# Rebalanced filler work and start-up loads in the cross-attention pipeline, and a deferred down projection for the last unconditional expert tile

A Trainium2 kernel in Tile, reviewed for correctness before it was run.

## The reference

~~~python
import numpy as np
import jax
import jax.numpy as jnp
def _softmax(x, axis=-1):
    return jax.nn.softmax(x, axis=axis)
def _gelu(x):
    return jax.nn.gelu(x, approximate=True)
def _silu(x):
    return jax.nn.silu(x)
def _sigmoid(x):
    return jax.nn.sigmoid(x)
def _layernorm(x, axis=-1, eps=1e-05):
    m = jnp.mean(x, axis=axis, keepdims=True)
    v = jnp.var(x, axis=axis, keepdims=True)
    return (x - m) / jnp.sqrt(v + eps)
def _scatter_add(tgt, idx, src, axis=0):
    return tgt.at[idx].add(src)
def _segment_sum(src, seg, n):
    return jax.ops.segment_sum(src, seg, n)
kernel_name = 'mk_flamingo_gated_d1_seqx_r4_56dd21'
def setup_inputs(seed: int=0):
    np.random.seed(seed)
    _w = jnp.asarray
    def _rec_inputs():
        import jax
        import jax.numpy as jnp
        _rk = jax.random.key(seed)
        x = -0.0003929 + 0.9999 * jax.random.normal(jax.random.fold_in(_rk, 1), (4, 512, 256), jnp.float32)
        _lenS = 512 - jax.random.randint(jax.random.fold_in(_rk, 7), (4,), 0, max(1, 512 // 4) + 1, jnp.int32)
        _lenS2 = 1601 - jax.random.randint(jax.random.fold_in(_rk, 8), (4,), 0, max(1, 1601 // 4) + 1, jnp.int32)
        _ctx_768P = jax.random.normal(jax.random.fold_in(_rk, 11), (4, 16, 192), jnp.float32)
        _ctx_768c = jax.random.dirichlet(jax.random.fold_in(_rk, 511), 0.3 * jnp.ones((16,), jnp.float32), (4, 1601))
        _ctx_768t = jnp.einsum('bsk,bkd->bsd', _ctx_768c, _ctx_768P)
        _ctx_768t = _ctx_768t * jax.lax.rsqrt(jnp.mean(jnp.square(_ctx_768t)) + 1e-12) * 0.953939
        ctx_768 = -0.00055796 + 0.999787 * (_ctx_768t + 0.3 * jax.random.normal(jax.random.fold_in(_rk, 611), (4, 1601, 192), jnp.float32))
        _g = jax.random.normal(jax.random.fold_in(_rk, 9001), (2, 1), jnp.float32)
        _g = jnp.sign(_g) * jnp.maximum(jnp.abs(_g), 1.0) + (_g == 0) * 1.0
        g_xattn = _g[0]
        g_ffn = _g[1]
        return (x, ctx_768, g_xattn, g_ffn)
    x, ctx_768, g_xattn, g_ffn = _rec_inputs()
    def _L0_xattn_setup():
        import jax, jax.numpy as jnp
        import numpy as np
        IMAGE_DIM = 256
        TEXT_DIM = 192
        NUM_HEADS = 16
        HEAD_DIM = IMAGE_DIM // NUM_HEADS
        key = jax.random.key(seed)
        ks = jax.random.split(key, 14)
        B, N, M = (4, 1024, 128)
        s_img = 1.0 / np.sqrt(IMAGE_DIM)
        s_txt = 1.0 / np.sqrt(TEXT_DIM)
        s_ff = 1.0 / np.sqrt(2 * IMAGE_DIM)
        return {'x': jax.random.normal(ks[0], (B, N, IMAGE_DIM), jnp.float32), 'y': jax.random.normal(ks[1], (B, M, TEXT_DIM), jnp.float32), 'Wq': jax.random.normal(ks[2], (IMAGE_DIM, IMAGE_DIM), jnp.float32) * s_img, 'bq': jax.random.normal(ks[3], (IMAGE_DIM,), jnp.float32) * s_img, 'Wk': jax.random.normal(ks[4], (TEXT_DIM, IMAGE_DIM), jnp.float32) * s_txt, 'bk': jax.random.normal(ks[5], (IMAGE_DIM,), jnp.float32) * s_txt, 'Wv': jax.random.normal(ks[6], (TEXT_DIM, IMAGE_DIM), jnp.float32) * s_txt, 'bv': jax.random.normal(ks[7], (IMAGE_DIM,), jnp.float32) * s_txt, 'W1': jax.random.normal(ks[8], (IMAGE_DIM, 2 * IMAGE_DIM), jnp.float32) * s_img, 'b1': jax.random.normal(ks[9], (2 * IMAGE_DIM,), jnp.float32) * s_img, 'W2': jax.random.normal(ks[10], (2 * IMAGE_DIM, IMAGE_DIM), jnp.float32) * s_ff, 'b2': jax.random.normal(ks[11], (IMAGE_DIM,), jnp.float32) * s_ff}
    _L0_xattn_all = _L0_xattn_setup()
    _L0_xattn_in = {k: v for k, v in _L0_xattn_all.items() if k in ('Wq', 'bq', 'Wk', 'bk', 'Wv', 'bv', 'W1', 'b1', 'W2', 'b2')}
    del _L0_xattn_all
    def _L0_ffn_setup():
        import jax, jax.numpy as jnp
        import numpy as np
        B, S, H, I, E_ROUTED, TOP_K = (8, 512, 256, 512, 8, 2)
        def _expert(x, Wg, Wu, Wd):
            return jax.nn.silu(x @ Wg.T) * (x @ Wu.T) @ Wd.T
        key = jax.random.key(seed)
        ks = jax.random.split(key, 9)
        s = 0.02
        return {'x': jax.random.normal(ks[0], (B, S, H), dtype=jnp.float32), 'Wg_s': jax.random.normal(ks[1], (I, H), dtype=jnp.float32) * s, 'Wu_s': jax.random.normal(ks[2], (I, H), dtype=jnp.float32) * s, 'Wd_s': jax.random.normal(ks[3], (H, I), dtype=jnp.float32) * s, 'Wg': jax.random.normal(ks[4], (E_ROUTED, I, H), dtype=jnp.float32) * s, 'Wu': jax.random.normal(ks[5], (E_ROUTED, I, H), dtype=jnp.float32) * s, 'Wd': jax.random.normal(ks[6], (E_ROUTED, H, I), dtype=jnp.float32) * s, 'Wr': jax.random.normal(ks[7], (E_ROUTED, H), dtype=jnp.float32) * s, 'rb': jnp.zeros((E_ROUTED,), dtype=jnp.float32)}
    _L0_ffn_all = _L0_ffn_setup()
    _L0_ffn_in = {k: v for k, v in _L0_ffn_all.items() if k in ('Wg_s', 'Wu_s', 'Wd_s', 'Wg', 'Wu', 'Wd', 'Wr', 'rb')}
    del _L0_ffn_all
    return {'x': x, 'ctx_768': ctx_768, 'g_xattn': g_xattn, 'g_ffn': g_ffn, 'L0_xattn_Wq': _L0_xattn_in['Wq'], 'L0_xattn_bq': _L0_xattn_in['bq'], 'L0_xattn_Wk': _L0_xattn_in['Wk'], 'L0_xattn_bk': _L0_xattn_in['bk'], 'L0_xattn_Wv': _L0_xattn_in['Wv'], 'L0_xattn_bv': _L0_xattn_in['bv'], 'L0_xattn_W1': _L0_xattn_in['W1'], 'L0_xattn_b1': _L0_xattn_in['b1'], 'L0_xattn_W2': _L0_xattn_in['W2'], 'L0_xattn_b2': _L0_xattn_in['b2'], 'L0_ffn_Wg_s': _L0_ffn_in['Wg_s'], 'L0_ffn_Wu_s': _L0_ffn_in['Wu_s'], 'L0_ffn_Wd_s': _L0_ffn_in['Wd_s'], 'L0_ffn_Wg': _L0_ffn_in['Wg'], 'L0_ffn_Wu': _L0_ffn_in['Wu'], 'L0_ffn_Wd': _L0_ffn_in['Wd'], 'L0_ffn_Wr': _L0_ffn_in['Wr'], 'L0_ffn_rb': _L0_ffn_in['rb']}
def reference(x, ctx_768, g_xattn, g_ffn, L0_xattn_Wq, L0_xattn_bq, L0_xattn_Wk, L0_xattn_bk, L0_xattn_Wv, L0_xattn_bv, L0_xattn_W1, L0_xattn_b1, L0_xattn_W2, L0_xattn_b2, L0_ffn_Wg_s, L0_ffn_Wu_s, L0_ffn_Wd_s, L0_ffn_Wg, L0_ffn_Wu, L0_ffn_Wd, L0_ffn_Wr, L0_ffn_rb):
    import jax
    import jax.numpy as jnp
    def _L0_xattn_ref(x, y, Wq, bq, Wk, bk, Wv, bv, W1, b1, W2, b2):
        import jax, jax.numpy as jnp
        import numpy as np
        IMAGE_DIM = 256
        TEXT_DIM = 192
        NUM_HEADS = 16
        HEAD_DIM = IMAGE_DIM // NUM_HEADS
        B, N, _ = x.shape
        M = y.shape[1]
        q = (x @ Wq + bq).reshape(B, N, NUM_HEADS, HEAD_DIM)
        k = (y @ Wk + bk).reshape(B, M, NUM_HEADS, HEAD_DIM)
        v = (y @ Wv + bv).reshape(B, M, NUM_HEADS, HEAD_DIM)
        scale = 1.0 / np.sqrt(HEAD_DIM)
        scores = jnp.einsum('bnhd,bmhd->bhnm', q, k) * scale
        attn = jax.nn.softmax(scores, axis=-1)
        out = jnp.einsum('bhnm,bmhd->bnhd', attn, v).reshape(B, N, IMAGE_DIM)
        h = jax.nn.relu(out @ W1 + b1)
        return h @ W2 + b2
    def _L0_ffn_ref(x, Wg_s, Wu_s, Wd_s, Wg, Wu, Wd, Wr, rb):
        import jax, jax.numpy as jnp
        import numpy as np
        B, S, H, I, E_ROUTED, TOP_K = (8, 512, 256, 512, 8, 2)
        def _expert(x, Wg, Wu, Wd):
            return jax.nn.silu(x @ Wg.T) * (x @ Wu.T) @ Wd.T
        shared = _expert(x, Wg_s, Wu_s, Wd_s)
        logits = jnp.einsum('bsh,eh->bse', x, Wr) + rb
        probs = jax.nn.sigmoid(logits)
        scores, idx = jax.lax.top_k(probs, TOP_K)
        cw = (jax.nn.one_hot(idx, E_ROUTED, dtype=x.dtype) * scores[..., None]).sum(-2)
        out = shared
        for e in range(E_ROUTED):
            out = out + cw[..., e:e + 1] * _expert(x, Wg[e], Wu[e], Wd[e])
        return out
    x = x + jnp.tanh(g_xattn[0]) * _L0_xattn_ref(_layernorm(x, axis=-1), ctx_768, L0_xattn_Wq, L0_xattn_bq, L0_xattn_Wk, L0_xattn_bk, L0_xattn_Wv, L0_xattn_bv, L0_xattn_W1, L0_xattn_b1, L0_xattn_W2, L0_xattn_b2)
    x = x + jnp.tanh(g_ffn[0]) * _L0_ffn_ref(_layernorm(x, axis=-1), L0_ffn_Wg_s, L0_ffn_Wu_s, L0_ffn_Wd_s, L0_ffn_Wg, L0_ffn_Wu, L0_ffn_Wd, L0_ffn_Wr, L0_ffn_rb)
    return x
_drawn_inputs = setup_inputs
def setup_inputs(seed=0):
    import zlib
    import numpy as np
    out = dict(_drawn_inputs(seed))
    spreads = {'L0_ffn_rb': (0.0, 0.8)}
    factors = {'L0_xattn_bq': 8.0,
     'L0_xattn_bk': 64.0,
     'L0_ffn_Wg': 3.174,
     'L0_ffn_Wu': 3.135,
     'L0_ffn_Wd': 3.135,
     'L0_ffn_Wr': 3.669,
     'L0_ffn_Wg_s': 3.177,
     'L0_ffn_Wu_s': 2.908,
     'L0_ffn_Wd_s': 2.914}
    for name, (base, spread) in spreads.items():
        noise = np.random.default_rng([zlib.crc32(name.encode()), seed]).standard_normal(out[name].shape)
        drawn = base * np.exp(spread * noise) if base else spread * noise
        out[name] = jnp.asarray(drawn.astype(out[name].dtype))
    for name, factor in factors.items():
        out[name] = (out[name] * factor).astype(out[name].dtype)
    return out
~~~

## The kernel before

This version passed the check below.

Parts that the change does not touch are left out, as marked.

~~~python
from contextlib import ExitStack
import concourse.bass as bass
import concourse.tile as tile
from concourse import mybir
from concourse.masks import make_identity, make_upper_triangular
from concourse._compat import with_exitstack
FP = mybir.dt.float32
AF = mybir.ActivationFunctionType
ALU = mybir.AluOpType
AX = mybir.AxisListType
PSUM = bass.MemoryType.PSUM
P = 128
EPS = 1e-5
HD = 16
HS = 32
HPG = P // HS
TOP = 2
I32 = mybir.dt.int32
U32 = mybir.dt.uint32
BF = mybir.dt.bfloat16
@with_exitstack
def kernel_body(
# ... lines 23 to 25 left out
    ctxT: bass.AP,
    gates: bass.AP,
    wq: bass.AP,
    bq: bass.AP,
    wk: bass.AP,
    bk: bass.AP,
    wv: bass.AP,
    bv: bass.AP,
    w1: bass.AP,
    b1: bass.AP,
# ... lines 36 to 45 left out
):
    nc = tc.nc
    B, D, M = ctxT.shape
    NT, H = x.shape
    S = NT // B
    NTB = S // P
    G = wq.shape[1] // P
    NG = B * G
    NH = G * HPG
    KC = D // 2
    NKT = -(-M // P)
    NCH = 4
    CH = -(-M // NCH)
    chunks = [(c * CH, min(CH, M - c * CH)) for c in range(NCH)]
    NW = M // S
    assert S == NTB * P and NW * S < M and M - NW * S <= P and NTB * NW + 1 == NKT
    ktiles = [(t * P, min(P, M - t * P)) for t in range(NKT)]
    NE = wgT.shape[0]
    NR = NE - 1
    I = wgT.shape[2]
    NI = I // P
    NF = w1.shape[1] // P
    SCALE = 1.0 / HD**0.5
    const = ctx.enter_context(tc.tile_pool(name="const", bufs=1))
    resid = ctx.enter_context(tc.tile_pool(name="resid", bufs=1))
    ident = const.tile([P, P], FP, name="ident")
    make_identity(nc, ident)
    xs = []
    for b in range(B):
        xb = resid.tile([P, NTB, H], FP, name=f"xb{b}")
        xs.append(xb)
    def load_x(b, parts=1):
        n = NTB // parts
        for k in range(parts):
            r = b * S + k * n * P
            nc.sync.dma_start(
                out=xs[b][:, k * n : (k + 1) * n, :],
                in_=x[r : r + n * P, :].rearrange("(t p) h -> p t h", p=P),
            )
    x2T = resid.tile([P, 2, NT], FP, name="x2T")
    TILES = (TOP * NT + NR * (P - 1)) // P
# ... lines 87 to 89 left out
    lgt = resid.tile([P, NT // P, NR], FP, name="lgt")
# ... lines 91 to 101 left out
    gt = const.tile([P, 2], FP, name="gt")
    bq_t = const.tile([P, G], FP, name="bq_t")
    b1_t = const.tile([P, NF], FP, name="b1_t")
    rb_t = const.tile([P, NR], FP, name="rb_t")
    ord_t = const.tile([P, NR], FP, name="ord_t")
    wr_t = const.tile([P, 2, NR], FP, name="wr_t")
    w_sh = resid.tile([P, 6, I], FP, name="w_sh")
    last = ExitStack()
    p2 = last.enter_context(tc.tile_pool(name="p2", bufs=2))
    p1 = last.enter_context(tc.tile_pool(name="p1", bufs=1))
    w1_t = p1.tile([P, 2, NF * P], FP, name="w1_t")
    w2_t = p1.tile([P, NF, H], FP, name="w2_t")
    b2_t = p1.tile([P, H], FP, name="b2_t")
    xattn = ExitStack()
    sp2 = xattn.enter_context(tc.tile_pool(name="sp2", bufs=2, side="right"))
    sp1 = xattn.enter_context(tc.tile_pool(name="sp1", bufs=1, side="right"))
    esp = xattn.enter_context(tc.tile_pool(name="esp", bufs=10, side="right"))
    wq_t = sp1.tile([P, 2, G * P], FP, name="wq_t")
    wq_d = sp1.tile([P, 2, NH * HD], FP, name="wq_d")
    bq_d = sp1.tile([P, 2], FP, name="bq_d")
    bk_d = sp1.tile([P, 2], FP, name="bk_d")
    wk_t = sp1.tile([KC, 2, NH * HD], FP, name="wk_t")
    wv_t = sp1.tile([KC + 1, 2, G * P], FP, name="wv_t")
    ps_ms = ctx.enter_context(tc.tile_pool(name="ps_ms", bufs=1, space=PSUM))
    ps_av = ctx.enter_context(tc.tile_pool(name="ps_av", bufs=1, space=PSUM))
    ps_sc = xattn.enter_context(tc.tile_pool(name="ps_sc", bufs=3, space=PSUM))
    ps_mx = xattn.enter_context(tc.tile_pool(name="ps_mx", bufs=3, space=PSUM))
    ctx_t = sp1.tile([KC + 1, 2, M], FP, name="ctx_t")
    nc.vector.memset(ctx_t[KC : KC + 1, 1, :], 1.0)
    ks = [sp1.tile([P, M], FP, name=f"ks_{n}") for n in range(3)]
    qs = [sp1.tile([P, S], FP, name=f"qs_{n}") for n in range(2)]
    vs = [sp1.tile([P, NH, HS], FP, name=f"vs_{n}") for n in range(NKT + 2)]
    neg = sp1.tile([P, NTB, HPG, HS], FP, name="neg")
    nc.gpsimd.memset(ks[0][:, :S], 1.0)
    nc.gpsimd.memset(ks[0][:, S:], 1.0)
    for t in ks[1:]:
        nc.gpsimd.memset(t, 1.0)
    nc.gpsimd.memset(neg, 0.0)
    for n, t in enumerate(vs):
        engine = nc.gpsimd if n % 2 else nc.vector
        engine.memset(t[:, :, HD:], 1.0)
    def load_ctx(b, parts=((0, M),)):
        for o, n in parts:
            nc.sync.dma_start(
                out=ctx_t[:KC, :, o : o + n],
                in_=ctxT[b].rearrange("(c p) m -> p c m", p=KC)[:, :, o : o + n],
            )
    wk_slots = p1.tile([P, NF, S], FP, tag="hid", name="wk_slots")[:KC, :2, :]
    def without_gaps(dst, src, queue):
        for n in range(2):
            queue.dma_start(
                out=dst[n * HPG * HD : (n + 1) * HPG * HD, :],
                in_=src.rearrange("(j r) (h g) -> g j r h", r=HS, g=2)[n, :, :HD, :],
            )
    def first_loads():
        nc.scalar.dma_start(out=wk_slots, in_=wk.rearrange("(c p) n -> p c n", p=KC))
        load_x(0, 2)
        load_ctx(0, chunks[:2])
        nc.sync.dma_start(out=wq_t, in_=wq.rearrange("(c p) n -> p c n", p=P))
        load_ctx(0, chunks[2:])
        without_gaps(bk_d, bk, nc.scalar)
        nc.scalar.dma_start(out=bq_t, in_=bq)
        nc.scalar.dma_start(out=gt, in_=gates.partition_broadcast(P))
        nc.scalar.dma_start(
            out=wv_t[KC : KC + 1, 1, :], in_=bv.rearrange("(o n) -> o n", o=1)
        )
        nc.sync.dma_start(out=wv_t[:KC], in_=wv.rearrange("(c p) n -> p c n", p=KC))
    def other_loads():
        without_gaps(bq_d, bq, nc.sync)
        for b in range(1, B):
            load_x(b)
        for h in range(NH):
            nc.sync.dma_start(
# ... lines 175 to 178 left out
        nc.sync.dma_start(out=w2_t, in_=w2.rearrange("(c p) n -> p c n", p=P))
        nc.sync.dma_start(out=b2_t, in_=b2.partition_broadcast(P))
        nc.sync.dma_start(out=rb_t, in_=rb.partition_broadcast(P))
        nc.sync.dma_start(out=ord_t, in_=order.partition_broadcast(P))
        nc.sync.dma_start(out=wr_t, in_=wrT.rearrange("(c p) e -> p c e", p=P))
    tg = const.tile([P, 2], FP, name="tg")
    def ln_stats(mv, t, src):
        st = p2.tile([P, 6], FP, tag="bnst")
        nc.vector.bn_stats(st, src)
        nc.vector.bn_aggr(mv[:, t, :], st)
    mv1 = const.tile([P, NT // P, 2], FP, name="mv1")
    rstd1 = const.tile([P, NT // P], FP, name="rstd1")
    mv2 = const.tile([P, NT // P, 2], FP, name="mv2")
    rstd2 = const.tile([P, NT // P], FP, name="rstd2")
# ... lines 193 to 195 left out
    def side():
        if sides:
            sides.append(sides.pop(0))
            pool, tag = sides[0]
            return pool.tile([P, S], FP, tag=tag, name=tag)
        return ps_ms.tile([P, S], FP, tag="ms", name="ms")
    def rows(b):
        return slice(b * NTB, (b + 1) * NTB)
    def stats1(b, t):
        ln_stats(mv1, b * NTB + t, xs[b][:, t, :])
    def rstd_of(b, mv, rstd, engine):
        var = p2.tile([P, NTB], FP, tag="var")
        nc.vector.tensor_scalar(var, mv[:, rows(b), 1], EPS, None, ALU.add)
        first = p2.tile([P, NTB], I32, tag="first")
# ... lines 210 to 213 left out
        for n in range(3):
            sq = p2.tile([P, NTB], FP, tag="sq")
            engine.tensor_tensor(sq, y, y, ALU.mult)
            engine.tensor_tensor(sq, sq, var, ALU.mult)
            to = rstd[:, rows(b)]
            if engine is nc.vector:
                engine.scalar_tensor_tensor(to, sq, 1.5, y, ALU.add, ALU.mult)
            else:
                engine.tensor_scalar(sq, sq, 1.5, None, ALU.add)
                engine.tensor_tensor(to, y, sq, ALU.mult)
            y = to
    xn = {}
    def apply(b, mv, rstd, engine):
        xn[b] = p2.tile([P, NTB, H], FP, tag="xn", name=f"xn_{b}")
# ... lines 228 to 237 left out
    def turned(b, c, dst, ps):
        ps = side() if ps is None else ps
        for t in range(NTB):
            nc.tensor.transpose(
                ps[:, t * P : (t + 1) * P], xn[b][:, t, c * P : (c + 1) * P], ident
            )
        nc.scalar.copy(dst, ps)
    def make_xnT(b, c, ps=None):
        if c == 0:
            xnT[b] = sp1.tile([P, 2, S], FP, tag="xnT", name=f"xnT_{b}")
        turned(b, c, xnT[b][:, c, :], ps)
    def half_of(h):
        return slice(0, S) if h is None else slice(h * S // 2, (h + 1) * S // 2)
    def home_of(i):
        qT[i] = qs[i % 2]
        mxs[i] = sp2.tile([P, NTB, HPG, NCH], FP, tag="mxs", name=f"mxs_{i}")
    def first_q(i, ps=None):
        home_of(i)
        ps = side() if ps is None else ps
        for c in range(2):
            nc.tensor.matmul(
                ps,
                lhsT=wq_t[:, c, i * P : (i + 1) * P],
                rhs=xnT[0][:, c, :],
                start=(c == 0),
                stop=(c == 1),
            )
        nc.scalar.activation(qT[i], ps, AF.Identity, bias=bq_t[:, i : i + 1])
    def make_q(b, h2, h):
        ps = side()
        n = half_of(h)
        for c in range(2):
            nc.tensor.matmul(
                ps[:, n],
                lhsT=wq_d[:, c, h2 * P : (h2 + 1) * P],
                rhs=xnT[b][:, c, n],
                start=(c == 0),
                stop=(c == 1),
            )
        if not h:
            qd[b, h2] = sp1.tile([P, S], FP, tag="qd", name=f"qd_{b}_{h2}")
        nc.scalar.activation(
            qd[b, h2][:, n], ps[:, n], AF.Identity, bias=bq_d[:, h2 : h2 + 1]
        )
    def spread_q(i):
        b, g = divmod(i, G)
        home_of(i)
        for j in range(HPG):
            r = (g % 2 * HPG + j) * HD
            nc.sync.dma_start(
                out=qT[i][j * HS : j * HS + HD, :], in_=qd[b, g // 2][r : r + HD, :]
            )
    def make_k(b, h2, part, ps=None):
        if part == 0:
            kd[b, h2] = sp1.tile([P, M], FP, tag="kd", bufs=2, name=f"kd_{b}_{h2}")
        o, n = chunks[part]
        ps = side() if ps is None else ps
        for c in range(2):
            nc.tensor.matmul(
                ps[:, :n],
                lhsT=wk_t[:, c, h2 * P : (h2 + 1) * P],
                rhs=ctx_t[:KC, c, o : o + n],
                start=(c == 0),
                stop=(c == 1),
            )
        nc.scalar.activation(
            kd[b, h2][:, o : o + n], ps[:, :n], AF.Identity, bias=bk_d[:, h2 : h2 + 1]
        )
    def spread(i, queues=(nc.sync,), part=slice(0, M)):
        b, g = divmod(i, G)
        for j in range(HPG):
            r = (g % 2 * HPG + j) * HD
            queues[j % len(queues)].dma_start(
                out=ks[i % 3][j * HS : j * HS + HD, part], in_=kd[b, g // 2][r : r + HD, part]
            )
    def v_of(b, kt):
        return vs[(b * NKT + kt) % (NKT + 2)]
    def make_v(b, kt):
        o, n = ktiles[kt]
        ps = side()
        heads = wv_t.rearrange("p c (h d) -> p c h d", d=HS)
        for c in range(2):
            r = slice(0, KC + c)
            nc.tensor.matmul(
                ps[:n, : NH * HD],
# ... lines 323 to 326 left out
            )
        nc.scalar.copy(
            v_of(b, kt)[:n, :, :HD],
            ps[:n, : NH * HD].rearrange("p (h d) -> p h d", d=HD),
        )
    def slot_of(j):
        return slice(j * HS, (j + 1) * HS)
    REST = M - NW * S
    def maximum(i, u, j, ps, n=0):
        last = u == NTB * NW
        qb, c = (n, NW) if last else divmod(u, NW)
        nc.tensor.matmul(
            ps[:, n * REST : (n + 1) * REST] if last else ps,
            lhsT=qT[i][slot_of(j), qb * P : (qb + 1) * P],
            rhs=ks[i % 3][slot_of(j), c * S : min(c * S + S, M)],
            start=True,
            stop=True,
        )
    def reduce_max(i, u, j, ps):
        if u < NTB * NW:
            qb, c = divmod(u, NW)
            nc.vector.tensor_reduce(mxs[i][:, qb, j, c : c + 1], ps, AX.X, ALU.max)
        else:
            nc.vector.tensor_reduce(
                mxs[i][:, :, j, NW : NW + 1].rearrange("p t o -> p (t o)"),
# ... lines 352 to 355 left out
    def run(burst):
        made = []
        for first, then, at, j, pool, tag in burst:
            made.append(pool.tile([P, S], FP, tag=tag, name=tag))
            first(*at, j, made[-1])
        for n in range(1, NTB):
            for (first, then, at, j, pool, tag), ps in zip(burst, made):
                if first is maximum and at[1] == NTB * NW:
                    first(*at, j, ps, n)
        return [lambda b=b, ps=ps: b[1](*b[2], b[3], ps) for b, ps in zip(burst, made)]
    def negate(i):
# ... lines 367 to 374 left out
    def turn_neg(i):
        negT[i] = side()
        for t in range(NTB):
            nc.tensor.transpose(
                negT[i][:, t * P : (t + 1) * P],
                neg[:, t].rearrange("p j d -> p (j d)"),
                ident,
            )
    def qA_add(i):
        qA[i] = sp2.tile([P, S], FP, tag="qA", name=f"qA_{i}")
        nc.vector.tensor_tensor(qA[i], qT[i], negT[i], ALU.add)
    def score(i, kt, j, ps):
        o, n = ktiles[kt]
        r = slot_of(j)
# ... lines 389 to 392 left out
    def exponent(i, kt, j, ps):
        n = ktiles[kt][1]
        es[(i * NKT + kt) % 2, j] = esp.tile([P, S], FP, tag="es", name="es")
        nc.scalar.activation(es[(i * NKT + kt) % 2, j][:n], ps[:n], AF.Exp, scale=SCALE)
    av = {}
    def add_values(i, kt, h=None):
        b, g = divmod(i, G)
        if kt == 0:
            av[i] = ps_av.tile([P, S], FP, tag="av", name=f"av_{i}")
# ... lines 402 to 411 left out
        if kt == NKT - 1 and h != 0:
            avs[i] = p2.tile([P, S], FP, tag="avs", name=f"avs_{i}")
            nc.vector.tensor_copy(avs[i], av[i])
    def collect(i):
        b, g = divmod(i, G)
        if g % 2 == 0:
            oR[b] = p1.tile([P, S], FP, tag="oR", name=f"oR_{i}")
            oS[b] = p1.tile([P, S], FP, tag="oS", name=f"oS_{i}")
# ... lines 420 to 424 left out
    LOTS = 8
    def divide(b, h2, t):
        if h2 == t == 0:
            oT[b] = p1.tile([P, 2, S], FP, tag="oT", name=f"oT_{b}")
# ... lines 429 to 431 left out
    def normalize(i):
        b, g = divmod(i, G)
        if g == 2:
            toks[b] = p1.tile([P, NTB, P], FP, tag="oS", name=f"toks_{b}")
# ... lines 436 to 441 left out
        rec = p2.tile([P, NTB, HPG, 1], FP, tag="rec")
# ... lines 443 to 454 left out
    def make_oT(b):
        ps = side()
        for t in range(NTB):
            nc.tensor.transpose(ps[:, t * P : (t + 1) * P], toks[b][:, t, :], ident)
        nc.scalar.copy(oT[b][:, 1, :], ps)
    def mlp_in(b, f, h=None):
        if f == 0 and not h:
            hid[b] = p1.tile([P, NF, S], FP, tag="hid", name=f"hid_{b}")
        ps = side()
        n = half_of(h)
        for c in range(2):
            nc.tensor.matmul(
# ... lines 467 to 473 left out
    def mlp_out(b, t, h=None):
        ps = side()
        n = slice(0, H) if h is None else slice(h * H // 2, (h + 1) * H // 2)
        for f in range(NF):
            nc.tensor.matmul(
                ps[:, n],
                lhsT=hid[b][:, f, t * P : (t + 1) * P],
                rhs=w2_t[:, f, n],
                start=(f == 0),
                stop=(f == NF - 1),
            )
        if not h:
            ys[b, t] = p2.tile([P, H], FP, tag="y", name=f"y_{b}_{t}")
        nc.vector.tensor_tensor(ys[b, t][:, n], ps[:, n], b2_t[:, n], ALU.add)
    def residual(b, t):
        xt = xs[b][:, t, :]
        nc.vector.scalar_tensor_tensor(xt, ys[b, t], tg[:, 0:1], xt, ALU.mult, ALU.add)
        ln_stats(mv2, b * NTB + t, xt)
    def route(b, part):
        if part == 0:
            nc.sync.dma_start(
                out=rows_x[b * S : (b + 1) * S, :].rearrange("(t p) h -> p t h", p=P),
                in_=xn[b],
            )
        if part < 2:
            turned(b, part, x2T[:, part, b * S : (b + 1) * S], None)
            return
        ts = range(NTB // 2 * (part - 2), NTB // 2 * (part - 1))
        ps = side().rearrange("p (t e) -> p t e", t=NTB)[:, : len(ts), :NR]
        for n, t in enumerate(ts):
            tt = b * NTB + t
            for c in range(2):
                nc.tensor.matmul(
                    ps[:, n, :],
                    lhsT=x2T[:, c, tt * P : (tt + 1) * P],
                    rhs=wr_t[:, c, :],
                    start=(c == 0),
# ... lines 511 to 518 left out
    LAST = NG * NKT - 1
    late = {s: [] for s in range(-2, LAST + 1)}
    large = set()
    def put(where, i, kt, work, *args):
        if where is late and work not in (spread, spread_q, collect, divide, load_ctx, load_expert, stats1, rstd_of, apply, residual):
            large.add(i * NKT + kt)
        where[i * NKT + kt].append(lambda: work(*args))
    def put_all(i, kts, pieces):
        for kt, piece in zip(kts, pieces, strict=True):
            put(late, i, kt, *piece)
    for b in range(B):
        i = b * G
        nb = b + 1 if b + 1 < B else None
        for g in range(G):
            if i + g:
                put(late, i + g, *((1, normalize) if i + g == NG - 1 else (0, collect)), i + g - 1)
        if b:
            put_all(i, range(NCH), [(make_k, b, 1, part) for part in range(NCH)])
            put(late, i, NCH - 1, spread, i + 2)
            put_all(i, range(2, 2 + LOTS), [(divide, b - 1, 1, t) for t in range(LOTS)])
        put_all(i, (4, 5), [(make_q, b, 1, h) for h in range(2)])
        put(late, i, 5, spread_q, i + 2)
        put(late, i + 1, 0, spread, i + 3)
        put(late, i + 1, 2, spread_q, i + 3)
        if b:
            mlp = [(mlp_in, b - 1, n % NF, n // NF) for n in range(2 * NF)]
            put_all(i, (7, 8, 9, 10, 12), mlp[: NF + 1])
            put_all(i + 1, (0, 1, 2), mlp[NF + 1 :])
            for n in range(2 * NTB):
                put(late, i + 1, 3 + n, mlp_out, b - 1, n // 2, n % 2)
                if n % 2:
                    put(late, i + 1, 4 + n, residual, b - 1, n // 2)
            put(late, i + 1, 11, rstd_of, b - 1, mv2, rstd2, nc.gpsimd)
            put(late, i + 1, 11, apply, b - 1, mv2, rstd2, nc.gpsimd)
            put_all(i + 2, (8, 9, 10, 12), [(route, b - 1, n) for n in range(4)])
        put_all(i + 2, range(2, 2 + LOTS), [(divide, b, 0, t) for t in range(LOTS)])
        if nb:
            put(late, i, 4, load_ctx, nb)
            for t in range(NTB):
                put(late, i, 6 + t, stats1, nb, t)
            put(late, i + 1, 3, rstd_of, nb, mv1, rstd1, nc.gpsimd)
            put(late, i + 1, 3, apply, nb, mv1, rstd1, nc.gpsimd)
            if not b:
                put(late, i + 1, 8, load_expert, 0, w_sh)
            put_all(i + 2, range(NCH), [(make_k, nb, 0, part) for part in range(NCH)])
            put(late, i + 2, NCH - 1, spread, i + 4)
            put_all(i + 2, (4, 5), [(make_xnT, nb, c) for c in range(2)])
            put_all(i + 2, (6, 7), [(make_q, nb, 0, h) for h in range(2)])
            put(late, i + 2, 7, spread_q, i + 4)
            put(late, i + 3, 0, spread, i + 5)
            put(late, i + 3, 2, spread_q, i + 5)
            vals = [(make_v, nb, kt) for kt in range(NKT)]
            put_all(i + 1, (12,), vals[:1])
            put_all(i + 3, [kt for kt in range(NKT) if kt != NKT - 2], vals[1:])
    for n, kt in enumerate(range(NKT - NCH - 1, NKT)):
        put(late, 0, n - 2, make_v, 0, kt)
    def step(s):
        scores = divmod(s + 1, NKT) if 0 <= s + 1 <= LAST else None
        mi, u = divmod(s + 2, NKT)
        maxima = (mi + 1, u) if mi + 1 < NG else None
        turning = u == 0 and mi < NG
        halves = maxima and s > 0 and s % NKT and s not in large
        if turning:
            negate(mi)
        for half in range(2):
            burst = []
            for n in range(2):
                if scores and not maxima and not half:
                    burst.append((score, exponent, scores, 2 * n, ps_sc, "sc"))
                    burst.append((score, exponent, scores, 2 * n + 1, ps_mx, "mx"))
                if scores and maxima:
                    burst.append((score, exponent, scores, 2 * half + n, ps_sc, "sc"))
                if maxima:
                    burst.append((maximum, reduce_max, maxima, 2 - 2 * half + n, ps_mx, "mx"))
            empty = run(burst)
            if half and turning:
                qA_add(mi)
            for bank in empty:
                bank()
            if not half:
                if s >= 0:
                    add_values(*divmod(s, NKT), 0 if halves else None)
                if turning:
                    turn_neg(mi)
        if halves:
            add_values(*divmod(s, NKT), 1)
        for work in late[s]:
            work()
    with tc.manual_schedule(
        engines={
# ... lines 609 to 613 left out
    ):
        first_loads()
        warm = ps_av.tile([P, S], FP, tag="av", name="warm")
        for n in range(4):
            nc.tensor.matmul(warm, lhsT=ks[0][:, :P], rhs=ks[0][:, :S], start=True, stop=True)
        for c in range(2):
            nc.scalar.copy(
                wk_t[:, c, :].rearrange("p (h d) -> p h d", d=HD),
                wk_slots[:, c, :].rearrange("p (h d) -> p h d", d=HS)[:, :, :HD],
            )
        for t in range(NTB):
            stats1(0, t)
        rstd_of(0, mv1, rstd1, nc.vector)
        apply(0, mv1, rstd1, nc.vector)
        def first_k(part):
            pool, tag = (ps_mx, "mx") if part == NCH - 1 else (ps_sc, "sc")
            make_k(0, 0, part, ps=pool.tile([P, S], FP, tag=tag, name="k0"))
        first_k(0)
        first_k(1)
        spread(0, (nc.sync, nc.scalar), slice(0, 2 * CH))
        for c in range(2):
            make_xnT(0, c, ps_mx.tile([P, S], FP, tag="mx", name="xnT0"))
        first_k(2)
        first_q(0, ps_sc.tile([P, S], FP, tag="sc", name="q0"))
        first_k(3)
        spread(0, (nc.sync,), slice(2 * CH, M))
        spread(1)
        firsts = [qb * NW + c for c in range(NW) for qb in range(NTB)] + [NTB * NW]
        for n, u in enumerate(firsts):
            banks = [(ps_mx, "mx") if j % 2 else (ps_sc, "sc") for j in range(HPG)]
            for bank in run([(maximum, reduce_max, (0, u), j, *banks[j]) for j in range(HPG)]):
                bank()
            if n == 0:
                first_q(1)
            elif n <= NCH:
                make_k(0, 1, n - 1)
            else:
                make_v(0, n - NCH - 1)
            if n == NCH + 1:
                spread(2)
                other_loads()
                nc.scalar.activation(tg, gt, AF.Tanh)
                for c in range(2):
                    nc.scalar.copy(
                        wq_d[:, c, :].rearrange("p (h d) -> p h d", d=HD),
                        wq_t[:, c, :].rearrange("p (h d) -> p h d", d=HS)[:, :, :HD],
# ... lines 660 to 663 left out
    w_pool = ctx.enter_context(tc.tile_pool(name="w_pool", bufs=1, side="right"))
    up_pool = ctx.enter_context(tc.tile_pool(name="up_pool", bufs=2, side="right"))
    ps_g = ctx.enter_context(tc.tile_pool(name="ps_g", bufs=2, space=PSUM))
    ps_u = ctx.enter_context(tc.tile_pool(name="ps_u", bufs=2, space=PSUM))
    ps_o = ctx.enter_context(tc.tile_pool(name="ps_o", bufs=2, space=PSUM))
    w_all = w_pool.tile([P, NR, 6, I], FP, name="w_all")
# ... lines 670 to 672 left out
    def shared_pieces(b):
        hT, gp = {}, {}
        def half(f, ps, off):
            for c in range(2):
                nc.tensor.matmul(
                    ps,
                    lhsT=w_sh[:, off + c, f * P : (f + 1) * P],
                    rhs=x2T[:, c, b * S : (b + 1) * S],
                    start=(c == 0),
                    stop=(c == 1),
                )
        def gate(f):
            gp[f] = ps_g.tile([P, S], FP, tag="g", name="gp")
            half(f, gp[f], 0)
        def up(f):
            ps = ps_u.tile([P, S], FP, tag="u", name="up")
            half(f, ps, 2)
            sg = up_pool.tile([P, S], FP, tag="sg")
            nc.scalar.activation(sg, gp[f], AF.Silu)
            hT[f] = up_pool.tile([P, S], FP, tag="hT", name=f"hT_{b}_{f}", bufs=5)
            nc.vector.tensor_tensor(hT[f], sg, ps, ALU.mult)
        def down(t):
            op = ps_o.tile([P, H], FP, tag="o", name="op")
# ... lines 696 to 711 left out
    def fill(n):
        for _ in range(n):
            next(shared)()
    every = {
        mybir.EngineType.PE,
# ... lines 717 to 741 left out
    moe = ctx.enter_context(tc.tile_pool(name="moe", bufs=1, reuse_waits="tile"))
    work = ctx.enter_context(tc.tile_pool(name="work", bufs=2, reuse_waits="tile"))
    NTT = NT // P
    NJ = TOP * NTT
    shp = [P, NTT, NR]
    triu = moe.tile([P, P], FP, name="triu")
    make_upper_triangular(nc, triu, 1.0, diag=False)
    ones = moe.tile([P, P], FP, name="ones")
    nc.gpsimd.memset(ones, 1.0)
    steps_i = moe.tile([P, P], I32, name="steps_i")
    nc.gpsimd.iota(steps_i, pattern=[[1, P]], base=0, channel_multiplier=0)
    steps = moe.tile([P, P], FP, name="steps")
    nc.vector.tensor_copy(steps, steps_i)
    pair_i = moe.tile([P, NJ, 2], I32, name="pair_i")
    nc.gpsimd.iota(pair_i[:, :, 0], pattern=[[1, NJ]], base=-NJ, channel_multiplier=0)
    nc.gpsimd.iota(pair_i[:, :, 1], pattern=[[0, NJ]], base=0, channel_multiplier=1)
    pair = moe.tile([P, NJ, 2], BF, name="pair")
    nc.vector.tensor_copy(pair, pair_i)
    held = [moe.tile([P, 4, I], FP, name=f"held_{n}") for n in range(2)]
    xg = [moe.tile([P, H], FP, name=f"xg_{n}") for n in range(4)]
    for t in xg:
        nc.gpsimd.memset(t, 0.0)
    prob = moe.tile(shp, FP, name="prob")
    picks = [moe.tile(shp, FP, name=f"pick{k}") for k in range(TOP)]
    cw_all = moe.tile([P, NJ], FP, name="cw_all")
    cws = [cw_all[:, k * NTT : (k + 1) * NTT] for k in range(TOP)]
    tile_e = moe.tile([1, TILES], I32, name="tile_e")
    tiles_used = moe.tile([1, 1], I32, name="tiles_used")
    place = moe.tile([P, NJ], FP, name="place")
    at_tile = moe.tile([P, NJ], FP, name="at_tile")
    at_row = moe.tile([P, NJ], FP, name="at_row")
    dest = moe.tile([P, TILES], U32, name="dest")
    in_rows_w = moe.tile([P, TILES], U32, name="in_rows_w")
    wts = moe.tile([P, TILES], FP, name="wts")
    nc.gpsimd.memset(wts, 0.0)
    token = moe.tile([P, TILES], U32, name="token")
    hits = moe.tile(shp, FP, name="hits")
    both = moe.tile(shp, FP, name="both")
    def choose():
        ordb = ord_t.unsqueeze(1).to_broadcast(shp)
        nc.scalar.activation(prob, lgt, AF.Sigmoid)
        left = moe.tile(shp, FP, name="left")
        top = moe.tile([P, NTT, 1], FP, name="top")
# ... lines 785 to 795 left out
    def find_places():
        flat = both.rearrange("p t e -> p (t e)")
        before = ps_ms.tile([P, S], FP, tag="ms", name="before")[:, : NTT * NR]
        nc.tensor.matmul(before, lhsT=triu, rhs=flat, start=True, stop=True)
        total = ps_av.tile([P, S], FP, tag="av", name="total")[:, : NTT * NR]
        nc.tensor.matmul(total, lhsT=ones, rhs=flat, start=True, stop=True)
        tot = moe.tile(shp, FP, name="tot")
        nc.vector.tensor_copy(tot.rearrange("p t e -> p (t e)"), total)
        acc = [moe.tile(shp, FP, name=f"acc{k}") for k in range(2)]
# ... lines 805 to 814 left out
        full = moe.tile(wide, FP, name="full")
        marks = moe.tile([P, NTT], FP, name="marks")
# ... lines 817 to 823 left out
        used = moe.tile([P, NR], FP, name="used")
        nc.vector.tensor_reduce(used, full, AX.X, ALU.add)
        ends = [moe.tile([P, NR], FP, name=f"ends{k}") for k in range(2)]
# ... lines 827 to 832 left out
        base = moe.tile([P, NR], FP, name="base")
# ... lines 834 to 836 left out
        row = moe.tile(shp, FP, name="row")
# ... lines 838 to 859 left out
        past = moe.tile(owner, FP, name="past")
# ... lines 861 to 866 left out
        te = moe.tile([1, TILES], FP, name="te")
# ... lines 868 to 870 left out
    PART = 8
    whose = {}
    def prepare(part):
        js = slice(part * PART, (part + 1) * PART)
        if part == 0:
            whose[0] = ps_av.tile([P, S], FP, tag="av", name="whose")[:, : 2 * TILES]
# ... lines 877 to 879 left out
        in_row = work.tile(rows_of, BF, tag="in_row", name="in_row")
# ... lines 881 to 886 left out
        in_tile = work.tile(tiles_of, BF, tag="in_tile", name="in_tile")
# ... lines 888 to 893 left out
        values = work.tile(both_of, BF, tag="values", name="values")
# ... lines 895 to 900 left out
        return in_row, values
    def invert(part, in_row, values):
        for j in range(PART):
            at = part * PART + j
# ... lines 905 to 911 left out
    def addresses():
        d = moe.tile([P, TILES], FP, name="dest_f")
# ... lines 914 to 916 left out
        second = moe.tile([P, TILES], FP, name="second")
# ... lines 918 to 931 left out
    xT = {}
    hT2 = {}
    def fetch(i):
        if i < TILES:
            nc.gpsimd.indirect_dma_start(
                out=xg[i % 4],
                out_offset=None,
# ... lines 939 to 943 left out
    def fetch_weight(i):
        if i < TILES:
            nc.gpsimd.indirect_dma_start(
                out=wts[:, i : i + 1],
                out_offset=None,
# ... lines 949 to 953 left out
    def take(i):
        ps = ps_ms.tile([P, S], FP, tag="ms", name="tx")[:, :H].rearrange(
            "p (c n) -> p c n", n=P
        )
        for c in range(2):
            nc.tensor.transpose(ps[:, c, :], xg[i % 4][:, c * P : (c + 1) * P], ident)
        xT[i] = work.tile([P, 2, P], FP, tag="xT", name=f"xT_{i}")
        nc.scalar.copy(xT[i], ps)
    def hold(i, o, engine):
        if i < TILES:
            e = engine.value_load(tile_e[0:1, i : i + 1], min_val=0, max_val=NR - 1)
            at = engine.snap(e * (6 * I))
            (nc.scalar.copy if engine is nc.scalar else nc.vector.tensor_copy)(
                held[i % 2].rearrange("p c i -> p (c i)")[:, o * I : (o + 2) * I],
                w_flat[:, bass.ds(at + o * I, 2 * I)],
            )
    def half(i, ps, off):
# ... lines 971 to 979 left out
    def give(i):
        ps = ps_o.tile([P, H], FP, tag="o", name="y_ps")
        for f in range(NI):
            nc.tensor.matmul(
                ps,
                lhsT=hT2[i][:, f * P : (f + 1) * P],
                rhs=w_flat[:, bass.ds(owners[i] + 4 * I + f * H, H)],
                start=(f == 0),
                stop=(f == NI - 1),
            )
        y = work.tile([P, H], FP, tag="y", bufs=3)
        nc.vector.tensor_scalar(y, ps, wts[:, i : i + 1], None, ALU.mult)
        ins = nc.gpsimd.indirect_dma_start(
            out=rows_y,
            out_offset=bass.IndirectOffsetOnAxis(ap=dest[:, i : i + 1], axis=0),
# ... lines 995 to 1004 left out
    def run_tiles(first, end):
        for i in range(first, end):
            own(i)
            gp = ps_g.tile([P, I], FP, tag="g", name="gp")
            half(i, gp, 0)
            up = ps_u.tile([P, I], FP, tag="u", name="up")
            half(i, up, 2)
            sg = work.tile([P, I], FP, tag="sg")
            nc.scalar.activation(sg, gp, AF.Silu)
            hT2[i] = work.tile([P, I], FP, tag="hT2", name=f"hT2_{i}")
            nc.vector.tensor_tensor(hT2[i], sg, up, ALU.mult)
            if i + 1 < end:
                take(i + 1)
            fetch(i + 3)
            fetch_weight(i + 1)
            hold(i + 2, 0, nc.vector)
            hold(i + 2, 2, nc.scalar)
            if i > first:
                give(i - 1)
            elif i == 0:
                fill(1)
            if i == SURE - 2:
                n_used.append(nc.values_load(tiles_used, min_val=0, max_val=TILES))
    n_used = []
    SURE = TOP * NT // P + NR // 2 - 1
    with tc.manual_schedule(engines=every):
        choose()
        fill(3)
        finding = find_places()
        next(finding)
        fill(2)
        next(finding)
        ready = [prepare(0)]
        for _ in finding:
            pass
        fill(4)
        for part in range(NJ // PART):
            if part + 1 < NJ // PART:
                ready.append(prepare(part + 1))
            invert(part, *ready[part])
            hold(part // 2, part % 2 * 2, nc.scalar)
            if part + 1 < NJ // PART:
                fill(2)
        addresses()
# ... lines 1049 to 1051 left out
        fetch_weight(0)
        fill(5)
        take(0)
        fill(1)
        run_tiles(0, SURE)
        fill(1)
        give(SURE - 1)
    with tc.If(n_used[0] > SURE):
        with tc.manual_schedule(engines=every):
            take(SURE)
            run_tiles(SURE, TILES)
            give(TILES - 1)
    with tc.manual_schedule(
        engines={mybir.EngineType.PE, mybir.EngineType.DVE, mybir.EngineType.Pool}
    ):
        yk = {}
        for b in range(B):
            for k in range(TOP):
                yk[b, k] = w_all[:, TOP * b + k, 0:2, :].rearrange(
                    "p c (k h) -> p (c k) h", h=H
                )
                r = k * NT + b * S
# ... lines 1074 to 1110 left out
def _laid_out(inputs):
# ... lines 1112 to 1133 left out
    return {
        "x": a["x"].reshape(-1, a["x"].shape[-1]),
        "ctxT": a["ctx_768"].transpose(0, 2, 1),
        "gates": np.concatenate([a["g_xattn"], a["g_ffn"]]),
        "wq": slots(a["L0_xattn_Wq"]),
        "bq": columns(slots(a["L0_xattn_bq"])),
        "wk": slots(a["L0_xattn_Wk"]),
        "bk": columns(slots(a["L0_xattn_bk"], 1.0)),
        "wv": slots(a["L0_xattn_Wv"]),
        "bv": slots(a["L0_xattn_bv"], 1.0).reshape(-1),
        "w1": w1s.reshape(n, -1),
        "b1": columns(a["L0_xattn_b1"]),
# ... lines 1146 to 1155 left out
def kernel(**inputs):
# ... lines 1157 to 1161 left out
    for name, v in _laid_out(inputs).items():
        v = np.ascontiguousarray(v)
        arrays[f"in_{name}"] = v
        args.append(
            nc.dram_tensor(f"in_{name}", v.shape, mybir.dt.from_np(v.dtype), kind="ExternalInput").ap()
# ... lines 1167 to 1169 left out
    args.append(nc.dram_tensor("out", flat, FP, kind="ExternalOutput").ap())
# ... lines 1171 to 1175 left out
~~~

## The change

The change spreads projection and MLP work more evenly over the attention steps. Batch 1's first key projection moves a group earlier in eighths, its queries are made in quarters, and the last batch's keys, queries and previous-batch MLP move to quieter steps. The start-up loads are interleaved so that the first tokens and first context chunk arrive sooner, and a tiny ScalarE copy is issued early. In the expert phase, the down projection of tile `SURE - 1` runs after the conditional tail. Its hidden activations wait in a part of `x2T` that is no longer needed.

~~~diff
--- before.py
+++ after.py
@@ -73,11 +73,11 @@
     xs = []
     for b in range(B):
         xb = resid.tile([P, NTB, H], FP, name=f"xb{b}")
         xs.append(xb)
-    def load_x(b, parts=1):
+    def load_x(b, parts=1, which=None):
         n = NTB // parts
-        for k in range(parts):
+        for k in range(parts) if which is None else which:
             r = b * S + k * n * P
             nc.sync.dma_start(
                 out=xs[b][:, k * n : (k + 1) * n, :],
                 in_=x[r : r + n * P, :].rearrange("(t p) h -> p t h", p=P),
@@ -145,8 +145,9 @@
             nc.sync.dma_start(
                 out=ctx_t[:KC, :, o : o + n],
                 in_=ctxT[b].rearrange("(c p) m -> p c m", p=KC)[:, :, o : o + n],
             )
+    early = const.tile([P, 1], FP, name="early")
     wk_slots = p1.tile([P, NF, S], FP, tag="hid", name="wk_slots")[:KC, :2, :]
     def without_gaps(dst, src, queue):
         for n in range(2):
             queue.dma_start(
@@ -154,18 +155,17 @@
                 in_=src.rearrange("(j r) (h g) -> g j r h", r=HS, g=2)[n, :, :HD, :],
             )
     def first_loads():
         nc.scalar.dma_start(out=wk_slots, in_=wk.rearrange("(c p) n -> p c n", p=KC))
-        load_x(0, 2)
-        load_ctx(0, chunks[:2])
+        nc.scalar.copy(early, ident[:, :1])
+        load_x(0, 2, (0,))
+        load_ctx(0, chunks[:1])
+        load_x(0, 2, (1,))
+        load_ctx(0, chunks[1:2])
         nc.sync.dma_start(out=wq_t, in_=wq.rearrange("(c p) n -> p c n", p=P))
         load_ctx(0, chunks[2:])
         without_gaps(bk_d, bk, nc.scalar)
         nc.scalar.dma_start(out=bq_t, in_=bq)
-        nc.scalar.dma_start(out=gt, in_=gates.partition_broadcast(P))
-        nc.scalar.dma_start(
-            out=wv_t[KC : KC + 1, 1, :], in_=bv.rearrange("(o n) -> o n", o=1)
-        )
         nc.sync.dma_start(out=wv_t[:KC], in_=wv.rearrange("(c p) n -> p c n", p=KC))
     def other_loads():
         without_gaps(bq_d, bq, nc.sync)
         for b in range(1, B):
@@ -262,11 +262,11 @@
                 start=(c == 0),
                 stop=(c == 1),
             )
         nc.scalar.activation(qT[i], ps, AF.Identity, bias=bq_t[:, i : i + 1])
-    def make_q(b, h2, h):
+    def make_q(b, h2, h, of=2):
         ps = side()
-        n = half_of(h)
+        n = slice(h * S // of, (h + 1) * S // of)
         for c in range(2):
             nc.tensor.matmul(
                 ps[:, n],
                 lhsT=wq_d[:, c, h2 * P : (h2 + 1) * P],
@@ -286,12 +286,13 @@
             r = (g % 2 * HPG + j) * HD
             nc.sync.dma_start(
                 out=qT[i][j * HS : j * HS + HD, :], in_=qd[b, g // 2][r : r + HD, :]
             )
-    def make_k(b, h2, part, ps=None):
+    eighths = [(c * (CH // 2 + 1), min(CH // 2 + 1, M - c * (CH // 2 + 1))) for c in range(2 * NCH)]
+    def make_k(b, h2, part, ps=None, pieces=chunks):
         if part == 0:
             kd[b, h2] = sp1.tile([P, M], FP, tag="kd", bufs=2, name=f"kd_{b}_{h2}")
-        o, n = chunks[part]
+        o, n = pieces[part]
         ps = side() if ps is None else ps
         for c in range(2):
             nc.tensor.matmul(
                 ps[:, :n],
@@ -531,26 +532,37 @@
         nb = b + 1 if b + 1 < B else None
         for g in range(G):
             if i + g:
                 put(late, i + g, *((1, normalize) if i + g == NG - 1 else (0, collect)), i + g - 1)
-        if b:
+        if nb and b:
             put_all(i, range(NCH), [(make_k, b, 1, part) for part in range(NCH)])
             put(late, i, NCH - 1, spread, i + 2)
+        elif b:
+            pieces = [(make_k, b, 1, part, None, eighths) for part in range(2 * NCH)]
+            put_all(i, range(2 * NCH), pieces)
+            put(late, i, 2 * NCH - 1, spread, i + 2)
+        if b:
             put_all(i, range(2, 2 + LOTS), [(divide, b - 1, 1, t) for t in range(LOTS)])
-        put_all(i, (4, 5), [(make_q, b, 1, h) for h in range(2)])
-        put(late, i, 5, spread_q, i + 2)
+        q_at = (4, 5) if nb else (8, 9)
+        put_all(i, q_at, [(make_q, b, 1, h) for h in range(2)])
+        put(late, i, q_at[1], spread_q, i + 2)
         put(late, i + 1, 0, spread, i + 3)
         put(late, i + 1, 2, spread_q, i + 3)
         if b:
-            mlp = [(mlp_in, b - 1, n % NF, n // NF) for n in range(2 * NF)]
-            put_all(i, (7, 8, 9, 10, 12), mlp[: NF + 1])
-            put_all(i + 1, (0, 1, 2), mlp[NF + 1 :])
+            free = [(i, kt) for kt in ((7, 8, 9, 10, 12) if nb else (10, 12))]
+            free += [(i + 1, kt) for kt in range(NKT) if kt != NKT - 2 and (kt != NKT - 1 or not nb)]
+            free += [(i + 2, kt) for kt in range(3)]
+            free = iter(free)
+            for n in range(2 * NF):
+                put(late, *next(free), mlp_in, b - 1, n % NF, n // NF)
             for n in range(2 * NTB):
-                put(late, i + 1, 3 + n, mlp_out, b - 1, n // 2, n % 2)
+                at, kt = next(free)
+                put(late, at, kt, mlp_out, b - 1, n // 2, n % 2)
                 if n % 2:
-                    put(late, i + 1, 4 + n, residual, b - 1, n // 2)
-            put(late, i + 1, 11, rstd_of, b - 1, mv2, rstd2, nc.gpsimd)
-            put(late, i + 1, 11, apply, b - 1, mv2, rstd2, nc.gpsimd)
+                    put(late, *divmod(at * NKT + kt + 1, NKT), residual, b - 1, n // 2)
+            at = (i + 1, NKT - 2) if nb else (i + 2, 2)
+            put(late, *at, rstd_of, b - 1, mv2, rstd2, nc.gpsimd)
+            put(late, *at, apply, b - 1, mv2, rstd2, nc.gpsimd)
             put_all(i + 2, (8, 9, 10, 12), [(route, b - 1, n) for n in range(4)])
         put_all(i + 2, range(2, 2 + LOTS), [(divide, b, 0, t) for t in range(LOTS)])
         if nb:
             put(late, i, 4, load_ctx, nb)
@@ -559,12 +571,18 @@
             put(late, i + 1, 3, rstd_of, nb, mv1, rstd1, nc.gpsimd)
             put(late, i + 1, 3, apply, nb, mv1, rstd1, nc.gpsimd)
             if not b:
                 put(late, i + 1, 8, load_expert, 0, w_sh)
-            put_all(i + 2, range(NCH), [(make_k, nb, 0, part) for part in range(NCH)])
+            if b:
+                put_all(i + 2, range(NCH), [(make_k, nb, 0, part) for part in range(NCH)])
+                put_all(i + 2, (4, 5), [(make_xnT, nb, c) for c in range(2)])
+                put_all(i + 2, (6, 7), [(make_q, nb, 0, h) for h in range(2)])
+            else:
+                pieces = [(make_k, nb, 0, part, None, eighths) for part in range(2 * NCH)]
+                put_all(i + 1, range(2 * NCH), pieces)
+                put_all(i + 1, (8, 9), [(make_xnT, nb, c) for c in range(2)])
+                put_all(i + 2, (4, 5, 6, 7), [(make_q, nb, 0, h, 4) for h in range(4)])
             put(late, i + 2, NCH - 1, spread, i + 4)
-            put_all(i + 2, (4, 5), [(make_xnT, nb, c) for c in range(2)])
-            put_all(i + 2, (6, 7), [(make_q, nb, 0, h) for h in range(2)])
             put(late, i + 2, 7, spread_q, i + 4)
             put(late, i + 3, 0, spread, i + 5)
             put(late, i + 3, 2, spread_q, i + 5)
             vals = [(make_v, nb, kt) for kt in range(NKT)]
@@ -620,8 +638,12 @@
             nc.scalar.copy(
                 wk_t[:, c, :].rearrange("p (h d) -> p h d", d=HD),
                 wk_slots[:, c, :].rearrange("p (h d) -> p h d", d=HS)[:, :, :HD],
             )
+        nc.scalar.dma_start(out=gt, in_=gates.partition_broadcast(P))
+        nc.scalar.dma_start(
+            out=wv_t[KC : KC + 1, 1, :], in_=bv.rearrange("(o n) -> o n", o=1)
+        )
         for t in range(NTB):
             stats1(0, t)
         rstd_of(0, mv1, rstd1, nc.vector)
         apply(0, mv1, rstd1, nc.vector)
@@ -1010,9 +1032,12 @@
             up = ps_u.tile([P, I], FP, tag="u", name="up")
             half(i, up, 2)
             sg = work.tile([P, I], FP, tag="sg")
             nc.scalar.activation(sg, gp, AF.Silu)
-            hT2[i] = work.tile([P, I], FP, tag="hT2", name=f"hT2_{i}")
+            if i == SURE - 1:
+                hT2[i] = x2T[:, 0, :I]
+            else:
+                hT2[i] = work.tile([P, I], FP, tag="hT2", name=f"hT2_{i}")
             nc.vector.tensor_tensor(hT2[i], sg, up, ALU.mult)
             if i + 1 < end:
                 take(i + 1)
             fetch(i + 3)
@@ -1054,17 +1079,17 @@
         take(0)
         fill(1)
         run_tiles(0, SURE)
         fill(1)
-        give(SURE - 1)
     with tc.If(n_used[0] > SURE):
         with tc.manual_schedule(engines=every):
             take(SURE)
             run_tiles(SURE, TILES)
             give(TILES - 1)
     with tc.manual_schedule(
         engines={mybir.EngineType.PE, mybir.EngineType.DVE, mybir.EngineType.Pool}
     ):
+        give(SURE - 1)
         yk = {}
         for b in range(B):
             for k in range(TOP):
                 yk[b, k] = w_all[:, TOP * b + k, 0:2, :].rearrange(
~~~

## The check

The check is the build for the chip, then a run in the instruction-level simulator with its race detector on. The run must end, and the outputs must be finite and agree with the reference within bounds. The ways it can end:

A. it passes
B. a data race: two accesses to the same memory (SBUF, PSUM or DRAM) that nothing orders, a PSUM bank conflict among them
C. a semaphore race: a wait that different increments can meet, or an increment or clear that is not ordered with a wait and can change what the wait sees
D. deadlock or hang: instructions wait on each other for ever, whether the build finds the cycle, the simulator stops, or the run times out
E. NaN or inf turns up in an output or on the way
F. wrong values: finite, but they differ from the reference by more than the check allows
G. a read of memory that was never written or still holds another tile's data, or an access out of bounds
H. the build refuses the kernel: no space, an operand or instruction that the hardware rules do not allow, or a check of the builder such as low-precision accumulation
I. the chip stops the program with an error

## The review, before the run

Sizes: NTB=4, G=4, NKT=13, CH=401, NF=4, TILES=39, SURE=35. Step s = 13·i + kt.

**Single-slot tiles with moved first writes.** With manual order, a hang can come from an old tile's reader that comes after the new tile's first write.
- `kd` (2 slots): `kd_1_0` is now first written at (1,0) over `kd_0_0`, whose spreads 0 and 1 ran in the prologue. `kd_0_1` is still held for `spread(3)` at (1,0), in the other slot.
- `xnT` (1 slot): `xnT_1` is written at (1,8). `xnT_0`'s last readers are `make_q(0,1,·)` at (0,4) and (0,5).
- `qd` (1 slot): `qd_1_0` starts at (2,4). `qd_0_1` is last read by `spread_q(3)` at (1,2).
- `ctx_t`: `load_ctx(1)` at (0,4) follows the last `make_v(0,12)` at s=2 and precedes `make_k(1,0)` at (1,0).
- `oT`: `mlp_in(2,…)` now ends at (13,5), and `divide(3,0,0)` rewrites the slot at (14,2).
- `hid`: `hid_2` starts at (12,10), after `mlp_out(1,…)` ends at (9,10).
- `xn`: `xn_2` from the second layernorm, at (14,2), takes the slot that `make_xnT(3)` finished with at (10,5).

**Producers before consumers.** `spread(14)` at (12,7) is appended after the eighth `make_k` piece. `spread_q(14)` at (12,9) follows both query halves. Maxima of group 14 begin at s=167, which is (12,11), so both come first. `qs[0]` was last read by `qA_add(12)` at s=154. `ks[2]` was last used by group 11, also at s=154.

**The `free` iterator.** For b=1 and 2 it has 19 places for 16 items. It reproduces the old positions exactly, residuals included.

For b=3 it has 17 places. `mlp_in` gets (12,10), (12,12) and (13,0..5). `mlp_out` gets (13,6..10), (13,12), (14,0) and (14,1). The last residual is at (14,2), queued before `rstd_of` and `apply` there, and `route(2,0)` comes at (14,8). Turning steps (kt=11) receive no new `side()` work.

**Shapes.** The eighths are 7×201 + 194 = 1601. The quarters cover 0..512, and `if not h` allocates once. Every strict zip has equal lengths. Each piece reads only the columns it wrote of its own PSUM tile.

**`large` and `halves`.** Changing `large` only toggles split or whole value accumulation. `s % NKT` still keeps kt=0 whole, so the starting matmul is not split.

**Loads.** `gt` and the `bv` row move later on the ScalarE queue, still before the Tanh and `make_v`. `early` reads the built `ident` and has no reader.

**Deferred `give(SURE - 1)`.**
- `hT2[34] = x2T[:, 0, :I]` occupies batch 0's first 512 columns, same dtype and width. Routing has read them, and shared pieces appear to go by ascending batch. The `fill(1)` left after the loop should belong to batch 2. Tile orders VectorE's write after earlier PE reads.
- The conditional tail rotates `work` slots and writes nothing in `x2T`, so it cannot disturb `x2T`. `run_tiles(SURE, …)` does not call `give` on its first trip, so tile 34 is neither skipped nor repeated.
- `wts[:, 34]` is fetched at i=33. `dest` is complete before the tiles run.
- `owners[34]` must survive the If. It is defined in a dominating block, though `own` is not shown.
- `rows_y` is scattered before the `yk` loads in program order. The dynamic `w_flat` read precedes the `yk` overwrite of `w_all`. Both are tracked dependencies, of a kind that already crossed the If.
- `give` uses PE, DVE and Pool, all ordered in the final block.

**Space.** Visible SBUF tiles add up to about 212,480 bytes per partition, padded. The SBUF page of the Trainium skill leaves about 208 KiB, or 212,992 bytes. `early` adds one padded tile of 32 bytes, which fits unless hidden tiles use up the rest.

The place deserving least trust is `give(SURE - 1)` after the If: the `owners` register, and the unseen handling of `ins` for the scatter into `rows_y`. SBUF room comes second.

Chances: A 74, B 6, C 1, D 4, E 1, F 4, G 3, H 6, I 1.

Forecast: A

## The result

The version passed the check. It also gave the right result on a Trainium2 chip.

## An earlier try

An earlier version of this change produced NaN or inf:

~~~text
NonfiniteError: rows_y_74 has 256 nan elements, 0.1953125%
~~~

From that version to this one:

~~~diff
--- before.py
+++ after.py
@@ -1082,18 +1082,19 @@
         fill(1)
     with tc.If(n_used[0] > SURE):
         with tc.manual_schedule(engines=every):
             take(SURE)
             run_tiles(SURE, TILES)
             give(TILES - 1)
     with tc.manual_schedule(
         engines={mybir.EngineType.PE, mybir.EngineType.DVE, mybir.EngineType.Pool}
     ):
+        give(SURE - 1)
         yk = {}
         for b in range(B):
             for k in range(TOP):
                 yk[b, k] = w_all[:, TOP * b + k, 0:2, :].rearrange(
                     "p c (k h) -> p (c k) h", h=H
                 )
                 r = k * NT + b * S
                 nc.sync.dma_start(
                     out=yk[b, k],
@@ -1101,19 +1102,18 @@
                 )
         def store(b, t, n=2):
             r = b * S + t * P
             nc.sync.dma_start(
                 out=out[r : r + n * P, :].rearrange("(t p) h -> p t h", p=P),
                 in_=xs[b][:, t : t + n, :],
             )
         def add(b, k):
             nc.vector.tensor_tensor(xs[b], xs[b], yk[b, k], ALU.add)
-        give(SURE - 1)
         fill(6)
         add(0, 0)
         fill(1)
         add(0, 1)
         store(0, 0)
         store(0, 2)
         fill(1)
         add(1, 0)
         add(1, 1)
~~~

## Which parts matter

Each of these was run through the same check:

- the change without its part at lines 158 to 167 (from `load_x(0, 2)`) of the kernel before: passed the check
- the change without its part at lines 563 to 624 (from `put_all(i + 2, range(NCH), [(make_k, nb, 0, part) for part in range(NC`) of the kernel before: was refused by the build ("  line 1186, in kernel: with tile.TileContext(nc) as tc:")

## Why

**The deferred `give(SURE - 1)`.** This is the riskiest place, and the earlier try decides it. The only difference between the two versions is where that call stands relative to the `yk` loads from `rows_y`.

- In the earlier try the loads came first in code order, and the scatter in `give` came after them. The run stopped with `rows_y_74 has 256 nan elements, 0.1953125%`.
- 256 elements at that share is a block of 131072, which is S·H = 512·256. That is the size of one `yk[b, k]` load, and 256 elements is one row's worth. The load therefore met `rows_y` data that no scatter had written yet, and the simulator fills never-written memory with NaN.
- In the passing version `give(SURE - 1)` stands before `yk = {}`, so the scatter is the earlier access and the loads are the later ones. The race detector had no complaint.

The lines after the scatter are left out, so the exact mechanism that makes the loads wait is not shown.

**The weights that `give` reads.** The `yk` views cover `w_all[:, TOP * b + k, 0:2, :]`, columns 0 to 2·I of an expert. `give` reads `w_flat` from `owners[i] + 4 * I` on. With `owners[i]` the start of an expert, as `hold` computes it (`own` is left out), these columns are disjoint, so overwritten down weights do not explain the earlier NaN. The order of `rows_y` does.

**Where tile 34 waits.** SURE is 32 + 4 − 1 = 35 and TILES is 39. `hT2[i] = x2T[:, 0, :I]` keeps the activations outside the `work` pool, whose default is two slots. The tail makes four new `hT2` tiles, 35 to 38. In a `work` slot, tile 34's holder would be read after the If, while a tail tile taking its slot is first written inside the If. The new write would stand before the old read in code order; if the schedule keeps that order, its wait could not be met. This slip was not run.

**Tile 34 is given once.** In the tail's first trip `if i > first` is false, so `run_tiles(SURE, TILES)` does not give tile 34 again.

**The moved filler work.**
- `kd_1_0` takes the slot of `kd_0_0`, whose spreads are in the prologue.
- `xnT_1` is first written at (1,8), after the last `make_q` from `xnT_0` at (0,5).
- For b=3 the `free` list has 17 places for 16 items. The last `residual` is put at (14,2) ahead of `rstd_of` and `apply` in the same list.
- `spread(14)` follows the eighth key piece at (12,7).
- Putting `spread` back at `NCH - 1` for the last batch would copy key columns not yet made. This was not run.

**The loads.** The change without its part at lines 158 to 167 passed. That run loads `gt` and the `bv` row twice and leaves `early` neither written nor read. The new load order is therefore not needed for correctness.

The part at lines 563 to 624 also holds the re-added loads of `gt` and the `bv` row, which are inserted before line 624. Without it, `first_loads` no longer fetches them, yet `nc.scalar.activation(tg, gt, AF.Tanh)` still reads `gt`. The old `make_k`, `make_xnT` and `make_q` positions that the same omission restores had passed in the kernel before. The missing load of `gt` is thus the likelier cause of the refusal. The printed text names only the `TileContext` line, so this is an inference.

**Not settled.** Nothing shows whether `n_used[0] > SURE` held for the data used, so the tail's run-time path may not have been exercised. SBUF room is settled only in that the build accepted it.

## On a chip

The version gave the right result on a Trainium2 chip, but that run covers one routing of tokens, and nothing shown says whether the conditional tail was taken. The DMA page of the Trainium skill says that only a completion semaphore orders a DMA that reads what an earlier DMA wrote, so the `yk` loads depend on a wait for the scatter into `rows_y`; how that wait is made is not shown. What the earlier try would have read on a chip from unwritten `rows_y` rows is not shown.

## The review in hindsight

The forecast of A was right. The step that decided it was "`rows_y` is scattered before the `yk` loads in program order." The earlier try breaks exactly that order and ends in NaN. The review also named `give(SURE - 1)` after the If as the place deserving least trust.

The next sentence is right about the order but could have gone further: "The dynamic `w_flat` read precedes the `yk` overwrite of `w_all`." It sets this beside the `rows_y` order without comparing the columns. If `owners[i]` is the start of an expert, the bytes do not meet: the `yk` views use `0:2` of the six pieces, and `give` reads from `4 * I` on. Working out those columns would have left `rows_y` as the one of these two orders on which the values depend.

The note that `gt` and the `bv` row are loaded "still before the Tanh and `make_v`" checked the right thing. The refused run drops those re-added loads, although its text does not name the cause. The counts for `kd`, `xnT`, `free` and the spreads agree with the pass.

## What to carry to other kernels

When a producer is deferred past a block, put it ahead of every reader of its result in code order, DRAM included; the earlier try had it behind the loads and read NaN. Compare the exact columns of views that reuse a buffer, so that a real ordering need is told apart from an apparent one. When a load is moved, check that both the removal and the re-insertion are present: keeping both loads passed, while the run that lost the re-insertion, among other lines, was refused.
